# Transformer layer over eight batches: masked attention, layer norms, gated feed-forward

A Trainium2 kernel in raw Bass, and a series of changes to it. Each change is traced through the code, then its result is given.

The kernel runs five engine programs by hand-placed semaphores: SP and ACT issue DMAs, PE multiplies, ACT evaluates Exp, Silu and Gelu, DVE and Pool do the elementwise work. Before the batches, ACT loads the feed-forward weights in pieces through a few `RAW` buffers, rounds them, and sums the low 16 bits of each weight, which later gives `FLAG`. Each of eight batches then takes 16 attention steps (four head groups by four key tiles), with `scores_T` two steps ahead of `values`, and two normalisations that begin among these steps, followed by the feed-forward layers. SBUF tensors are placed at explicit addresses and many share bytes, so each reuse rests on a chain of semaphore counts. PE and SP wait for `flag_set` after the first attention and branch on `FLAG` to a path that reads preloaded weights or one that streams chunks through `WB`.

## The inputs

The reference program's inputs, by name, type and shape:

~~~text
L0_attn_embedded: float32 [8, 512, 256]
L0_attn_Wq: float32 [256, 256]
L0_attn_bq: float32 [256]
L0_attn_Wk: float32 [256, 256]
L0_attn_bk: float32 [256]
L0_attn_Wv: float32 [256, 256]
L0_attn_bv: float32 [256]
L0_attn_gamma: float32 [256]
L0_attn_beta: float32 [256]
L0_ffn_w1_w: float32 [1024, 256]
L0_ffn_w1_s: float32 [1024]
L0_ffn_w2_w: float32 [1024, 256]
L0_ffn_w2_s: float32 [1024]
L0_ffn_h1_w: float32 [1024, 1024]
L0_ffn_h1_s: float32 [1024]
L0_ffn_h2_w: float32 [1024, 1024]
L0_ffn_h2_s: float32 [1024]
L0_ffn_w3_w: float32 [256, 1024]
L0_ffn_w3_s: float32 [256]
~~~

## The kernel

This version passes the check below. Parts that the changes do not touch are left out, as marked.

~~~python
from contextlib import ExitStack
import concourse.bass as bass
from concourse import mybir
F32 = mybir.dt.float32
F32R = mybir.dt.float32r
I32 = mybir.dt.int32
U16 = mybir.dt.uint16
BF16 = mybir.dt.bfloat16
ALU = mybir.AluOpType
ACT = mybir.ActivationFunctionType
AX = mybir.AxisListType
P = 128
B, S, D = 8, 512, 256
H, HD = 16, 16
DH = 1024
QT = S // P
DT = D // P
HT = DH // P
QUAD = 4
NQUAD = H // QUAD
SPLIT = 4 * HD
ROWS = SPLIT + 2
VW = HD + 1
VX = 288
EPS = 1e-5
PIECE = 1024
STAGES = 3
SCALE = 1.0 / float(S) ** 0.5
RSQRT_SEED = float(0x5F3759DF)
TINY = 1e-30
NEWTON = 3
STEPS = NQUAD * QT
RING = 4
LAG = 2
X_AT = 5
SUMMED_AT = 11
MAXES = H * QT // 2
SAFE_SQUARES = 1e34
PAIRS = 2 * H
UNITS = H
X2_CUT = 3 * P
KB = 1024
def build_program(nc, x, xT, wqT, wkT, wvT, bqk, bv, gamma, beta, w1T, w2T, h1T, h2T, scales,
                  w3T, s3, ident, out):
    base = (nc.sbuf_base + 63) // 64 * 64
    top = [base]
    def place(name, shape, dt, at=None):
        size = 4
        for n in shape[1:]:
            size *= n
        where = top[0] if at is None else at
        if at is None:
            top[0] += (size + 31) // 32 * 32
        return nc.alloc_sbuf_tensor_at(name, shape, dt, offset=where)
    def both(name, shape, at=None):
        rounded = place(name, shape, F32R, at)
        return rounded, rounded[:].bitcast(F32)
# ... lines 58 to 62 left out
    WQ = place("wq", [P, DT, D], F32)
    WK = place("wk", [P, DT, D], F32)
    WV = place("wv", [P, DT, D], F32)
    A = top[0]
# ... lines 67 to 69 left out
    Z = place("z", [P, QT, D], F32, A)
    XB = place("x_plus_beta", [P, QT, D], F32, A + 4 * KB)
    PM = place("diag_probs", [P, 2, QUAD, P], F32, A + 24 * KB)
    QKlo, QKlo_f = both("qk_lo", [P, 2 * DT, S], A + 8 * KB)
    QKf = place("qk_full", [P, 2 * DT, S], F32, A + 16 * KB)
    QKhi, QKhi_f = both("qk_hi", [P, 2 * DT, S], A + 24 * KB)
    C = top[0]
    hidC_hi, hidC_hif = both("hidC_hi", [P, HT, S])
    hidC_full = place("hidC_full", [P, HT, S], F32, top[0])
    hidC_lo, hidC_lof = both("hidC_lo", [P, HT, S])
    X2hi, X2hif = both("x2T_hi", [P, DT, S], C)
    X2lo, X2lof = both("x2T_lo", [P, DT, S], C + 4 * KB)
    SIL = place("gate", [P, 2, S], F32, C + 8 * KB)
    PT = place("probsT", [P, RING, QUAD, S], F32, C)
    SQ = place("qk_squares", [P, 2 * DT, S], F32, C + 24 * KB)
    JUNK = place("low_halves", [P, 2, PIECE], BF16, C + 16 * KB)
    XT = place("xT_sb", [P, DT, S], F32)
    ZB = place("z_blocks", [P, HD, 2 * HD], F32)
    ST, ST_f = both("stacks", [P, 2, QUAD, 2, S])
    VXT = place("v_ones", [P, QT, VX], F32)
    X = place("x_tok", [P, QT, D], F32)
    Vm = place("v_negative", [P, QT, D], F32, top[0])
    T1 = place("scaled_y", [P, QT, D], F32, top[0])
    OUT = place("out_tok", [P, QT, D], F32)
    GAM = place("gamma_b", [P, D], F32)
    BET = place("beta_b", [P, D], F32)
    BV = place("bv_b", [P, D], F32)
    S3 = place("s3_b", [P, D], F32)
    ID = place("ident_sb", [P, P], F32)
    MASK = place("mask", [P, P], F32)
    ONE = place("ones_col", [P, 32], F32)
    RAW = [place(f"raw_weights{n}", [P, PIECE], F32, at) for n, at in enumerate((A, A + 4 * KB, top[0]))]
    WB = place("w_chunk", [P, 2, S], F32)
    BQK = place("bqk", [P, 2 * DT], F32)
    SC = place("scales", [P, 4, HT], F32)
    NEGM = place("neg_max", [P, 2, P], F32)
    MROW, MROW_f = both("max_rows", [MAXES, 2, 2, P])
    QSUM = place("qk_square_sums", [P, 2 * DT], F32)
    QSUM1 = place("qk_square_sum", [P, 1], F32)
    TABLE = place("table_loads", [P, 2], F32)
    GRANT = place("guard_skipped", [P, STEPS + 1], F32)
    REC = place("rec", [P, HD], F32)
    STAT = place("stats", [P, QT, 6], F32)
    MV = place("mean_var", [P, QT, 2], F32)
    NV = place("neg_half_var", [P, QT], F32)
    NY = place("rstd", [P, QT], F32)
    NY_i = NY[:].bitcast(I32)
    NT = place("newton_tmp", [P, QT], F32)
    LOST = place("lost", [P, 32], F32)
    LOST1 = place("lost_row", [P, 1], F32)
    ONESF = place("ones_f", [P, 1], F32)
    FLAG = place("inexact", [1, 1], I32)
    UNBOUNDED = place("scores_unbounded", [1, 1], I32)
    assert top[0] <= nc.sbuf_usable_end, top[0] - nc.sbuf_usable_end
    qk_rows = nc.dram_tensor("qk_rows", [4, D, 2, S], F32, kind="Internal").ap()
    max_rows = nc.dram_tensor("max_rows_d", [2, H * QT * P], F32, kind="Internal").ap()
    with ExitStack() as ctx:
        PS = ctx.enter_context(nc.psum_tensor("PS", [P, 8, 512], F32))
        def sem(name):
            return ctx.enter_context(nc.semaphore(name))
        consts_in, qk_w_in, v_w_in, bqk_in = sem("consts_in"), sem("qk_w_in"), sem("v_w_in"), sem("bqk_in")
        piece_in = [sem(f"piece_in{n}") for n in range(STAGES)]
        xT_in, x_in = sem("xT_in"), sem("x_in")
        stack_in = [sem("stack_in0"), sem("stack_in1")]
        chunk_in = [sem("chunk_in0"), sem("chunk_in1")]
        rows_stored, max_stored, out_stored = sem("rows_stored"), sem("max_stored"), sem("out_stored")
        consts_set, masks_set = sem("consts_set"), sem("masks_set")
        w_rounded, lost_summed = sem("w_rounded"), sem("lost_summed")
        lost_row_summed, lost_all_summed = sem("lost_row_summed"), sem("lost_all_summed")
        flag_set = sem("flag_set")
        qk_proj, v_proj = sem("qk_proj"), sem("v_proj")
        qk_biased = sem("qk_biased")
        qk_split = sem("qk_split")
        squared, squares_summed = sem("squared"), sem("squares_summed")
        range_known = sem("range_known")
        v_taken, v_step, v_ready = sem("v_taken"), sem("v_step"), sem("v_ready")
        scored = sem("scored")
# ... lines 147 to 166 left out
        def per_batch(body):
            for b in range(B):
                body(b, b == 0, b == B - 1)
        def after(engine, s, b, n, count):
            value = n * b + count
            if value > 0:
                engine.wait_ge(s, value)
        LOADS_S, LOADS_T = 32, 32
        IN_PER_BATCH = 2 * LOADS_S + 2 * LOADS_T
# ... lines 176 to 178 left out
        def step(layer, m, k):
            return ((layer - 2) * HT + m) * HT + k
        UNIT_AT = {2 + 7 * u + 2 * (u // (UNITS // 2)): u for u in range(UNITS)}
        TURN_AT = {58: 0, 116: 1}
# ... lines 183 to 188 left out
        START_BANKS = (0, 4)
        CHUNKS = 2 * HT + 2 * 2 * HT + QT * 4
# ... lines 191 to 194 left out
        PIECES = [(src, w, k, PIECE // w.shape[2])
                  for src, w in ((w1T, W1), (w2T, W2), (h1T, G1), (h2T, G2), (w3T, W3))
                  for k in range(0, w.shape[1], PIECE // w.shape[2])]
        N_CONSTS = 6
        @block.sync
        def _(sp):
# ... lines 201 to 206 left out
            for t, src in ((GAM, gamma), (BET, beta), (S3, s3)):
                sp.dma_start(t[:], src.rearrange("(a d) -> a d", a=1).to_broadcast([P, D])).then_inc(consts_in, 16)
            def load_stacks(b, group, transposed):
                n, back = 2 * H, 2 * QUAD * (group - 1)
                if group >= 2:
                    if transposed:
                        after(sp, scoredT, b, n, back)
                    else:
                        after(sp, scored, b, UNITS, back // 2)
                elif transposed:
                    after(sp, scored, b, UNITS, back // 2 + UNITS)
                else:
                    after(sp, scoredT, b, n, back)
                if group == 0 and not transposed:
                    after(sp, rows_stored, b, 8 * 16, 8 * 16)
                rows = qk_rows.rearrange("r (d h) a s -> (r d) h a s", d=HD)
                if not transposed:
                    for side in range(2):
                        heads = group * QUAD + 2 * side
                        sp.dma_start(ST_f[side * SPLIT:(side + 1) * SPLIT, group % 2, :, 0, :],
                                     rows[:, heads:heads + 2, :, :].rearrange("p h a s -> p (h a) s")).then_inc(
                                         stack_in[group % 2], 16)
                else:
                    sp.dma_start(ST_f[0:SPLIT, group % 2, :, :, :],
                                 rows[:, group * QUAD:(group + 1) * QUAD, :, :]).then_inc(stack_in[group % 2], 16)
                    if group % 2 == 0:
                        after(sp, max_stored, b, 32, 16 * (group // 2 + 1))
                    sp.dma_start(ST_f[SPLIT:ROWS, group % 2, :, 0, :],
                                 max_rows[:, group * QUAD * S:(group + 1) * QUAD * S].rearrange(
                                     "r (h s) -> r h s", h=QUAD)).then_inc(stack_in[group % 2], 16)
# ... lines 237 to 239 left out
                        after(sp, done, b, 2 * DT, (a + 1) * DT)
                        for r in products[a]:
                            sp.dma_start(qk_rows[r, :, a, :].rearrange("(t p) s -> p t s", p=P),
                                         part[:, a * DT:(a + 1) * DT, :]).then_inc(rows_stored, 16)
            def chunks(b, first, count, source):
                for c in range(first, first + count):
                    after(sp, chunk_used, b, CHUNKS, c - 1)
                    src, shape = source(c - first)
                    sp.dma_start(WB[:, c % 2, 0:shape[0] * shape[1]].rearrange("p (k m) -> p k m", m=shape[1]),
                                 src).then_inc(chunk_in[c % 2], 16)
            def store_max(b, half):
                after(sp, max_split, b, 2, half + 1)
                sp.dma_start(max_rows[:, half * MAXES * P:(half + 1) * MAXES * P].rearrange("r (q p) -> q r p", p=P),
                             MROW_f[:, half, :, :]).then_inc(max_stored, 16)
            def start_attention(b):
                store_max(b, 0)
                load_stacks(b, 0, True)
                store_max(b, 1)
            def feed_forward(b, last, general):
                def hidden(src, m):
                    return lambda c: (src.rearrange("(k p) m -> p k m", p=P)[:, 4 * c:4 * c + 4, m * P:(m + 1) * P], (4, P))
                def head_group(g):
                    if not last:
# ... lines 263 to 291 left out
                load_stacks(0, g, False)
            start_attention(0)
            def attention(b, first, last):
                if not last:
                    after(sp, v_proj, b, QT, QT)
                    sp.dma_start(XT[:], xT[(b + 1) * D:(b + 2) * D, :].rearrange("(t p) s -> p t s", p=P)).then_inc(xT_in, 16)
                load_stacks(b, 1, True)
                load_stacks(b, 2, True)
                after(sp, out_ready, b, QT, 0)
                sp.dma_start(X[:], x[b * S:(b + 1) * S, :].rearrange("(t p) d -> p t d", p=P)).then_inc(x_in, 16)
                if not first:
                    sp.dma_start(out[(b - 1) * S:b * S, :].rearrange("(t p) d -> p t d", p=P), OUT[:]).then_inc(out_stored, 16)
                load_stacks(b, 3, True)
                if not last:
                    store_rows(b + 1)
            def from_first_feed_forward(general):
                def body(b, first, last):
                    if not first:
                        attention(b, first, last)
                    feed_forward(b, last, general)
                per_batch(body)
            attention(0, True, False)
            sp.wait_ge(flag_set, 1)
            inexact = sp.value_load(FLAG[0:1, 0:1], min_val=0, max_val=1)
            with sp.If(inexact):
                from_first_feed_forward(True)
            with sp.Else():
                from_first_feed_forward(False)
# ... lines 320 to 325 left out
        def _(pool):
            nc.gpsimd.memset(MASK[:], 1.0).then_inc(masks_set, 1)
            nc.gpsimd.memset(ONE[:], 0.0).then_inc(masks_set, 1)
            pool.wait_ge(masks_set, 2)
            nc.gpsimd.affine_select(out=MASK[:], in_=MASK[:], compare_op=ALU.is_ge, fill=0.0, base=0,
                                    pattern=[[-1, P]], channel_multiplier=1).then_inc(masks_set, 1)
            nc.gpsimd.memset(ONE[:, HD:HD + 1], 1.0).then_inc(masks_set, 1)
            def low_part(n_before, b, full, hi, lo, m):
                after(pool, hi_done, b, 3 * HT, n_before + m + 1)
                nc.gpsimd.tensor_tensor(lo[:, m, :], full[:, m, :], hi[:, m, :], ALU.subtract).then_inc(lo_done, 1)
            def masks(b, s):
                kt = s % QT
                if s == 0:
                    after(pool, y_done, b, QT, 0)
                after(pool, probs_ready, b, 2 * STEPS, 2 * s + 2)
                after(pool, pv_done, b, STEPS, s - 1)
                nc.gpsimd.tensor_tensor(PM[:, s % 2, :, :], PT[:, s % RING, :, kt * P:(kt + 1) * P],
                                        MASK[:].rearrange("p (a m) -> p a m", a=1).to_broadcast([P, QUAD, P]),
                                        ALU.mult).then_inc(diag_ready, 1)
            def split_qk(b):
                for n in range(2 * DT):
                    after(pool, qk_biased, b, 2 * DT, n + 1)
                    nc.gpsimd.tensor_tensor(QKlo[:, n, :], QKf[:, n, :], QKhi_f[:, n, :],
                                            ALU.subtract).then_inc(qk_split, 1)
            def body(b, first, last):
                for s in range(STEPS):
                    masks(b, s)
                    if s == X_AT:
                        after(pool, x_in, b, 16, 16)
                        if b == 0:
                            pool.wait_ge(lost_summed, len(PIECES))
                        nc.gpsimd.tensor_tensor(XB[:], X[:], BET[:].rearrange("p (a d) -> p a d", a=1).to_broadcast(
                            [P, QT, D]), ALU.add).then_inc(beta_added, 1)
                if not last:
                    split_qk(b + 1)
                for m in range(HT):
                    low_part(0, b, hidA_full, hidA_hif, hidA_lo, m)
                for m in range(HT):
                    low_part(HT, b, hidC_full, hidC_hif, hidC_lo, m)
                for m in range(HT):
                    low_part(2 * HT, b, hidA_full, hidA_hif, hidA_lo, m)
            split_qk(0)
            pool.wait_ge(consts_in, 16 * N_CONSTS)
            per_batch(body)
        @block.scalar
        def _(act):
            def take_x2_hi(b, part):
                after(act, x2_turned, b, 2, part + 1)
                src, dst = x2_part(part)
                nc.scalar.activation(X2hi[:, :, dst], src, ACT.Identity).then_inc(x2_hi_done, 1)
            def bias_qk(b, parts):
                for n in parts:
                    after(act, qk_proj, b, 2 * DT, n + 1)
                    nc.scalar.activation(QKf[:, n, :], PS[:, bank_qk(n), :], ACT.Identity,
                                         bias=BQK[:, n:n + 1])
                    nc.scalar.activation(QKhi[:, n, :], PS[:, bank_qk(n), :], ACT.Identity,
                                         bias=BQK[:, n:n + 1]).then_inc(qk_biased, 1)
            def square_qk(b, n):
                after(act, qk_biased, b, 2 * DT, n + 1)
                nc.scalar.activation(SQ[:, n, :], QKhi_f[:, n, :], ACT.Square,
                                     accum_out=QSUM[:, n:n + 1]).then_inc(squared, 1)
            def load_piece(n):
                src, w, k, kts = PIECES[n]
                act.dma_start(RAW[n % STAGES][:].rearrange("p (k m) -> p k m", k=kts),
                              src.rearrange("(k p) m -> p k m", p=P)[:, k:k + kts, :]).then_inc(piece_in[n % STAGES], 16)
            def round_piece(n):
                _, w, k, kts = PIECES[n]
                act.wait_ge(piece_in[n % STAGES], 16 * (n // STAGES + 1))
                nc.scalar.activation(w[:, k:k + kts, :], RAW[n % STAGES][:].rearrange("p (k m) -> p k m", k=kts),
                                     ACT.Identity).then_inc(w_rounded, 1)
            def sum_lost(n):
                if n >= 2:
                    act.wait_ge(lost_summed, n - 1)
                halves = RAW[n % STAGES][:].bitcast(U16).rearrange("p (m two) -> p m two", two=2)
                nc.scalar.activation(JUNK[:, n % 2, :], halves[:, :, 0], ACT.Identity,
                                     accum_out=LOST[:, n:n + 1]).then_inc(lost_summed, 1)
            def body(b, first, last):
                for s in range(STEPS):
                    for pair in range(2):
                        after(act, scoredT, b, 2 * STEPS, 2 * s + pair + 1)
                        if s >= RING:
                            after(act, pv_done, b, STEPS, s - RING + 1)
                        nc.scalar.activation(PT[:, s % RING, 2 * pair:2 * pair + 2, :],
                                             PS[:, 2 * pair:2 * pair + 2, :], ACT.Exp,
                                             scale=SCALE).then_inc(exp_done, 1)
                if not last:
                    bias_qk(b + 1, range(DT))
                take_x2_hi(b, 0)
                if not last:
                    bias_qk(b + 1, range(DT, 2 * DT))
                take_x2_hi(b, 1)
                nc.scalar.activation(TABLE[:, 0:1], ONESF[:], ACT.Silu)
                for m in range(HT):
                    after(act, ffn1, b, 2 * HT, 2 * m + 1)
                    if m >= 2:
                        after(act, up_done, b, HT, m - 1)
                    nc.scalar.activation(SIL[:, m % 2, :], PS[:, bank1(m, 0), :], ACT.Silu,
                                         scale=SC[:, 0, m:m + 1]).then_inc(gate_done, 1)
                    if m < 2 * DT and not last:
                        square_qk(b + 1, m)
                for layer, full in ((2, hidC_full), (3, hidA_full)):
                    for m in range(HT):
                        after(act, ffn23, b, 2 * HT, (layer - 2) * HT + m + 1)
                        nc.scalar.activation(full[:, m, :], PS[:, bank23(m), :], ACT.Gelu,
                                             scale=SC[:, layer, m:m + 1]).then_inc(gelu_done, 1)
                if not last:
                    nc.scalar.activation(TABLE[:, 1:2], ONESF[:], ACT.Exp)
            act.wait_ge(consts_set, 1)
            nc.scalar.activation(TABLE[:, 0:1], ONESF[:], ACT.Identity)
            act.dma_start(WQ[:], wqT.rearrange("(t p) m -> p t m", p=P)).then_inc(qk_w_in, 16)
            act.dma_start(BQK[:], bqk).then_inc(bqk_in, 16)
            for n in range(STAGES):
                load_piece(n)
            act.wait_ge(bqk_in, 16)
            bias_qk(0, range(2 * DT))
            for n in range(2 * DT):
                square_qk(0, n)
            act.wait_ge(consts_in, 16 * N_CONSTS)
            for n in range(len(PIECES)):
                round_piece(n)
                sum_lost(n)
                if n + STAGES < len(PIECES):
                    act.wait_ge(w_rounded, n + 1)
                    act.wait_ge(lost_summed, n + 1)
                    load_piece(n + STAGES)
            act.wait_ge(lost_summed, len(PIECES))
            per_batch(body)
        @block.vector
        def _(dve):
            nc.vector.memset(ONESF[:], 1.0).then_inc(consts_set, 1)
            nc.vector.memset(ST_f[SPLIT:ROWS, :, :, 1, :], 1.0).then_inc(consts_set, 1)
            nc.vector.memset(VXT[:], 1.0).then_inc(consts_set, 1)
            nc.vector.memset(NEGM[:], 0.0).then_inc(consts_set, 1)
            def take_v(b):
                after(dve, v_proj, b, QT, QT)
                after(dve, pv_done, b, STEPS, 0)
                nc.vector.tensor_tensor(
                    v_part(slice(0, QT)),
                    PS[:, 2:4, :].rearrange("p a (t h e) -> p (a t) h e", t=2, e=HD),
                    BV[:].rearrange("p (a h e) -> p a h e", a=1, e=HD).to_broadcast([P, QT, H, HD]),
                    ALU.add).then_inc(v_taken, 1)
            def v_part(t):
                return VXT[:, t, 0:H * VW].rearrange("p t (h e) -> p t h e", e=VW)[:, :, :, 0:HD]
            def guard_v(b, t):
# ... lines 470 to 472 left out
                v, negative = v_part(slice(t, t + 1)), Vm[:, t:t + 1, :].rearrange("p t (h e) -> p t h e", e=HD)
                nc.vector.tensor_scalar(negative, v, 0.0, None, ALU.min).then_inc(v_step, 1)
                after(dve, v_step, b, QT, t + 1)
                nc.vector.scalar_tensor_tensor(out=v, in0=v, scalar=0.0, in1=negative,
                                               op0=ALU.max, op1=ALU.add).then_inc(v_ready, 1)
            def row_max(b, unit, bank=0):
                i, half = divmod(unit, 2)
                after(dve, scored, b, UNITS, unit + 1)
                for side in range(2):
                    h = i // 2 * QUAD + i % 2 + 2 * side
                    at = h % (H // 2) * QT + 2 * half
                    nc.vector.tensor_reduce(NEGM[:, h // (H // 2), at:at + 2],
                                            PS[:, bank + 2 * side:bank + 2 * side + 2, :], AX.X, ALU.max,
                                            negate=True).then_inc(maxed, 1)
            def sum_squares(b):
                after(dve, squared, b, 2 * DT, 2 * DT)
                nc.vector.tensor_reduce(QSUM1[:], QSUM[:], AX.X, ALU.add).then_inc(squares_summed, 1)
            def split_max(b, half):
                after(dve, max_turned, b, 2, half + 1)
                after(dve, max_stored, b, 32, 0)
                nc.vector.tensor_copy(MROW[:, half, 0, :], PS[0:MAXES, 0, 0:P]).then_inc(max_hi_done, 1)
                if half == 0:
                    nc.vector.tensor_scalar(UNBOUNDED[:], PS[0:1, 0, P:P + 1], SAFE_SQUARES, 0.0,
                                            ALU.is_le, ALU.is_equal).then_inc(range_known, 1)
                after(dve, max_hi_done, b, 2, half + 1)
                nc.vector.tensor_tensor(MROW[:, half, 1, :], PS[0:MAXES, 0, 0:P], MROW_f[:, half, 0, :],
                                        ALU.subtract).then_inc(max_split, 1)
            def guard(b, s, bounded):
                if bounded:
# ... lines 502 to 504 left out
                for pair in range(2):
                    after(dve, exp_done, b, 2 * STEPS, 2 * s + pair + 1)
                    p = PT[:, s % RING, 2 * pair:2 * pair + 2, :]
                    nc.vector.tensor_scalar(p, p, 0.0, None, ALU.max).then_inc(probs_ready, 1)
            def take_z(b, g):
                after(dve, pv_done, b, STEPS, QT * (g + 1))
                nc.vector.transpose(ZB[:], PS[:, 4 + g % 2, :].rearrange("p (r c) -> p c r", c=HD)).then_inc(zT_taken, 1)
                after(dve, zT_taken, b, NQUAD, g + 1)
                nc.vector.tensor_scalar(REC[:].rearrange("p (c e) -> p c e", e=1), ZB[:, :, HD:HD + 1], TINY, None,
                                        ALU.max).then_inc(rec_done, 1)
                after(dve, rec_done, b, 2 * NQUAD, 2 * g + 1)
                nc.vector.reciprocal(REC[:], REC[:]).then_inc(rec_done, 1)
                after(dve, rec_done, b, 2 * NQUAD, 2 * g + 2)
                if b == 0 and g == 0:
                    dve.wait_ge(lost_summed, len(PIECES))
                nc.vector.tensor_tensor(
                    Z[:, g, :].rearrange("p (c e) -> p c e", e=HD), ZB[:, :, 0:HD],
                    REC[:].rearrange("p (c e) -> p c e", e=1).to_broadcast([P, HD, HD]), ALU.mult).then_inc(z_taken, 1)
            def rstd(tiles, step, b, n, count, meanwhile=None):
                done = [count]
                y, nv, t = NY[:, tiles], NV[:, tiles], NT[:, tiles]
                one = tiles.stop - tiles.start == 1
                def then(ins, wait=True):
                    done[0] += 1
                    ins.then_inc(step, 1)
                    if wait:
                        after(dve, step, b, n, done[0])
                then(nc.vector.tensor_scalar(y, MV[:, tiles, 1], EPS, None, ALU.add))
                then(nc.vector.tensor_scalar(nv, y, -0.5, None, ALU.mult), False)
                then(nc.vector.tensor_scalar(NY_i[:, tiles], NY_i[:, tiles], -0.5, RSQRT_SEED, ALU.mult, ALU.add), False)
                if meanwhile is not None:
                    then(meanwhile(), False)
# ... lines 537 to 546 left out
                return done[0]
            def normalize(src, dst, t):
                return nc.vector.tensor_scalar(dst[:, t, :], src[:, t, :], MV[:, t, 0:1], NY[:, t:t + 1],
                                               ALU.subtract, ALU.mult)
            RS1, RS = 3 + 2 * NEWTON, 3 + 3 * NEWTON
            N_NORM = 2 + RS1
            N_TILE = 2 * N_NORM + 3
            N12 = QT * N_TILE
            def norm_steps(b, count):
                n = [count]
                def then(ins, wait=True):
                    n[0] += 1
                    ins.then_inc(norm_step, 1)
                    if wait:
                        after(dve, norm_step, b, N12, n[0])
                return n, then
            def statistics(src, t, b, n, then, meanwhile=None):
                then(nc.vector.bn_stats(STAT[:, t, :], src[:, t, :]))
                nc.vector.memset(NT[:, t:t + 1], 0.0)
                then(nc.vector.bn_aggr(MV[:, t, :], STAT[:, t, :]))
                n[0] = rstd(slice(t, t + 1), norm_step, b, N12, n[0], meanwhile)
            def first_norm(b, t):
                n, then = norm_steps(b, t * N_TILE)
                after(dve, z_taken, b, NQUAD, t + 1)
                if t == 0:
                    after(dve, x_in, b, 16, 16)
                then(nc.vector.tensor_tensor(Z[:, t, :], Z[:, t, :], X[:, t, :], ALU.add))
                statistics(Z, t, b, n, then, lambda: nc.vector.scalar_tensor_tensor(
                    out=Z[:, t, :], in0=Z[:, t, :], scalar=MV[:, t, 0:1], in1=GAM[:], op0=ALU.subtract, op1=ALU.mult))
                if t == 0:
                    after(dve, beta_added, b, 1, 1)
                then(nc.vector.scalar_tensor_tensor(out=X[:, t, :], in0=Z[:, t, :], scalar=NY[:, t:t + 1],
                                                    in1=XB[:, t, :], op0=ALU.mult, op1=ALU.add), False)
                assert n[0] == t * N_TILE + N_TILE - N_NORM
            def second_norm(b, t):
                n, then = norm_steps(b, t * N_TILE + N_TILE - N_NORM)
                after(dve, norm_step, b, N12, n[0])
                statistics(X, t, b, n, then)
                assert n[0] == (t + 1) * N_TILE
                normalize(X, X, t).then_inc(x2_ready, 1)
            def split_x2(b):
                for part in range(2):
                    after(dve, x2_hi_done, b, 2, part + 1)
                    src, dst = x2_part(part)
                    nc.vector.tensor_tensor(X2lo[:, :, dst], src, X2hif[:, :, dst], ALU.subtract).then_inc(x2_split, 1)
            N_LAST = 3 * QT + RS
            def add_y(b, tiles, back=0):
                for t in tiles:
# ... lines 595 to 599 left out
                    after(dve, y_taken, b, QT, t + 1 - QT * back)
                    nc.vector.tensor_tensor(X[:, t, :], X[:, t, :], T1[:, t, :], ALU.add).then_inc(last_step, 1)
                    after(dve, last_step, b, N_LAST, 2 * t + 1 - N_LAST * back)
                    nc.vector.bn_stats(STAT[:, t, :], X[:, t, :]).then_inc(last_step, 1)
# ... lines 604 to 616 left out
            def attention(b, first, bounded):
                for s in range(STEPS):
                    guard(b, s, bounded)
                    if LAG - 1 <= s < LAG + 2 and not first:
                        last_norm(b, (s - LAG + 1,))
                    g, ago = divmod(s - (QT - 1 + LAG), QT)
                    if ago == 0 and g >= 0:
                        take_z(b, g)
                    if ago == 1 and g >= 0:
                        first_norm(b, g)
                    if ago == 2 and g >= 0:
                        second_norm(b, g)
                    if first and s == SUMMED_AT:
                        dve.wait_ge(lost_summed, len(PIECES))
                        nc.vector.tensor_reduce(LOST1[:], LOST[:, 0:len(PIECES)], AX.X, ALU.add).then_inc(lost_row_summed, 1)
                    if first and s == SUMMED_AT + 2:
                        dve.wait_ge(lost_all_summed, 1)
                        nc.vector.tensor_scalar(FLAG[:], PS[0:1, 7, 0:1], 0.0, None, ALU.not_equal).then_inc(flag_set, 1)
                for g in range(NQUAD):
                    last_ago = STEPS - 1 - (QT - 1 + LAG) - QT * g
                    if last_ago < 0:
                        take_z(b, g)
                    if last_ago < 1:
                        first_norm(b, g)
                    if last_ago < 2:
                        second_norm(b, g)
            def body(b, first, last):
                after(dve, range_known, b, 1, 1)
                nc.vector.memset(GRANT[:, STEPS:], 0.0)
                unbounded = dve.value_load(UNBOUNDED[0:1, 0:1], min_val=0, max_val=1)
                with dve.If(unbounded):
                    attention(b, first, False)
                with dve.Else():
                    attention(b, first, True)
                split_x2(b)
                if not last:
                    take_v(b + 1)
                for m in range(HT):
                    after(dve, gate_done, b, HT, m + 1)
                    after(dve, ffn1, b, 2 * HT, 2 * m + 2)
                    if m == 0 and not last:
                        after(dve, qk_split, b, 2 * DT, 4 * DT)
                    if m == 4 and not last:
                        sum_squares(b + 1)
                        after(dve, rows_stored, b, 8 * 16, 16 * 16)
                    nc.vector.scalar_tensor_tensor(out=hidA_full[:, m, :], in0=PS[:, bank1(m, 1), :],
                                                   scalar=SC[:, 1, m:m + 1], in1=SIL[:, m % 2, :],
                                                   op0=ALU.mult, op1=ALU.mult).then_inc(up_done, 1)
                    after(dve, up_done, b, HT, m + 1)
                    nc.vector.tensor_copy(hidA_hi[:, m, :], hidA_full[:, m, :]).then_inc(hi_done, 1)
                for layer, full, hi in ((2, hidC_full, hidC_hi), (3, hidA_full, hidA_hi)):
                    for m in range(HT):
                        if not last:
                            for n in range(step(layer, m, 0), step(layer, m, HT)):
                                if n in TURN_AT:
                                    split_max(b + 1, TURN_AT[n])
                                if n in UNIT_AT:
                                    row_max(b + 1, UNIT_AT[n])
                        after(dve, gelu_done, b, 2 * HT, (layer - 2) * HT + m + 1)
                        nc.vector.tensor_copy(hi[:, m, :], full[:, m, :]).then_inc(hi_done, 1)
                        if not last and layer == 2 and m < QT:
                            guard_v(b + 1, m)
                add_y(b, range(QT - 1))
                if last:
                    last_norm(B)
            dve.wait_ge(consts_in, 16 * N_CONSTS)
            dve.wait_ge(consts_set, 4)
            take_v(0)
            for t in range(QT):
                guard_v(0, t)
            sum_squares(0)
            for half in range(2):
                for unit in range(half * UNITS // 2, (half + 1) * UNITS // 2):
                    row_max(0, unit, START_BANKS[unit % 2])
                split_max(0, half)
            per_batch(body)
        @block.tensor
        def _(pe):
            def project(b, parts):
                after(pe, xT_in, b, 16, 16)
                for n in parts:
                    if n == 0:
                        after(pe, y_taken, b, QT, -QT)
                    if n == DT:
                        after(pe, exp_done, b, 2 * STEPS, 0)
                    w, c = (WQ, WK)[n // DT], n % DT
                    for k in range(DT):
                        ins = nc.tensor.matmul(PS[:, bank_qk(n), :], w[:, k, c * P:(c + 1) * P], XT[:, k, :],
                                               start=(k == 0), stop=(k == DT - 1))
                    ins.then_inc(qk_proj, 1)
# ... lines 707 to 735 left out
            def keep_warm(bank, products):
                for _ in range(products):
                    nc.tensor.matmul(PS[:, bank, :], W1[:, 0, 0:P], W1[:, 0, 0:512], start=True, stop=True)
            def turn_max(b, half, pairs):
                after(pe, maxed, b, PAIRS, pairs)
                if half == 0:
                    after(pe, squares_summed, b, 1, 1)
                    nc.tensor.matmul(PS[0:1, 0, P:P + 1], QSUM1[:], ONESF[:], start=True, stop=True)
                nc.tensor.transpose(PS[:, 0, 0:P], NEGM[:, half, :], ID[:]).then_inc(max_turned, 1)
            def scores_T(b, s):
                g, kt = divmod(s, QT)
                if kt == 0:
                    after_stack(pe, b, g, True)
                for pair in range(2):
                    if s:
                        after(pe, exp_done, b, 2 * STEPS, 2 * s + pair - 1)
                    else:
                        after(pe, max_split, b, 2, 2)
                        after(pe, maxed, b, PAIRS, PAIRS)
                    for j in (2 * pair, 2 * pair + 1):
                        ins = nc.tensor.matmul(PS[:, j, :], ST[0:ROWS, g % 2, j, 1, kt * P:(kt + 1) * P],
                                               ST[0:ROWS, g % 2, j, 0, :], start=True, stop=True)
                    ins.then_inc(scoredT, 1)
            def values(b, s):
                g, kt = divmod(s, QT)
                bank = 4 + g % 2
                if kt == 0:
                    if g < 2:
                        after(pe, y_taken, b, QT, g - 1)
                    else:
                        after(pe, zT_taken, b, NQUAD, g - 1)
                after(pe, probs_ready, b, 2 * STEPS, 2 * s + 2)
                after(pe, v_ready, b, QT, QT)
                lo, hi = kt * P, (kt + 1) * P
                for j in range(QUAD):
                    nc.tensor.matmul(PS[32 * j:32 * j + 32, bank, lo:S], ONE[:, 0:32],
                                     PT[:, s % RING, j, lo:S], start=(kt == 0), stop=False,
                                     skip_group_check=True)
                if kt:
                    for j in range(QUAD):
                        h = g * QUAD + j
                        nc.tensor.matmul(PS[32 * j:32 * j + 32, bank, 0:lo], VXT[:, kt, VW * h:VW * h + 32],
                                         PT[:, s % RING, j, 0:lo], start=False, stop=False,
                                         skip_group_check=True)
                after(pe, diag_ready, b, STEPS, s + 1)
                for j in range(QUAD):
                    h = g * QUAD + j
                    ins = nc.tensor.matmul(PS[32 * j:32 * j + HD, bank, lo:hi], VXT[:, kt, VW * h:VW * h + HD],
                                           PM[:, s % 2, j, :], start=False, stop=(kt == QT - 1),
                                           skip_group_check=True)
                ins.then_inc(pv_done, 1)
# ... lines 787 to 798 left out
            def feed_forward(b, last, general):
                chunk = [0]
                def beside(n):
# ... lines 802 to 805 left out
                    if n in UNIT_AT:
                        row_scores(b + 1, UNIT_AT[n], behind_turn=UNIT_AT[n] == UNITS // 2)
                def product(out, kts, weights, data, when, signal, per_chunk, swapped=False, meanwhile=None):
                    for k in range(kts):
                        if meanwhile is not None:
# ... lines 811 to 829 left out
                    if general:
                        nc.tensor.drain().then_inc(chunk_used, 1)
                for m in range(HT):
                    for which, w in ((0, W1), (1, W2)):
# ... lines 834 to 867 left out
            for half in range(2):
                for unit in range(half * UNITS // 2, (half + 1) * UNITS // 2):
                    row_scores(0, unit, behind_turn=unit == UNITS // 2, banks=START_BANKS)
                if half == 1:
                    pe.wait_ge(w_rounded, 1)
                    after(pe, maxed, 0, PAIRS, PAIRS - 2)
                    keep_warm(START_BANKS[UNITS % 2], 5)
                turn_max(0, half, (half + 1) * H)
            keep_warm(4, 3)
            for s in range(LAG):
                scores_T(0, s)
                keep_warm(4, 2)
            pe.wait_ge(masks_set, 4)
            def attention(b):
                for s in range(LAG, STEPS):
                    scores_T(b, s)
                    values(b, s - LAG)
                    if b == 0 and s - LAG == SUMMED_AT:
                        pe.wait_ge(lost_row_summed, 1)
                        nc.tensor.matmul(PS[0:1, 7, 0:1], LOST1[:], ONESF[:], start=True, stop=True).then_inc(lost_all_summed, 1)
                for s in range(STEPS - LAG, STEPS):
                    values(b, s)
            def next_projections(b, last):
                if not last:
                    project(b + 1, range(DT))
                else:
                    keep_warm(7, 8)
                turn_x2(b, 0, last)
                if not last:
                    project(b + 1, range(DT, 2 * DT))
                    project_v(b + 1, range(QT - 1))
                else:
                    keep_warm(7, 32)
                turn_x2(b, 1, last)
                if not last:
                    project_v(b + 1, range(QT - 1, QT))
                else:
                    keep_warm(7, 4)
            def from_first_feed_forward(general):
                def body(b, first, last):
                    if not first:
                        attention(b)
                    next_projections(b, last)
                    feed_forward(b, last, general)
                per_batch(body)
            attention(0)
            pe.wait_ge(flag_set, 1)
            inexact = pe.value_load(FLAG[0:1, 0:1], min_val=0, max_val=1)
            pe.wait_ge(w_rounded, len(PIECES))
            with pe.If(inexact):
                from_first_feed_forward(True)
            with pe.Else():
                from_first_feed_forward(False)
_INS = {
# ... lines 922 to 925 left out
def kernel(L0_attn_embedded, L0_attn_Wq, L0_attn_bq, L0_attn_Wk, L0_attn_bk, L0_attn_Wv, L0_attn_bv,
# ... lines 927 to 932 left out
    def turned(w):
        return np.ascontiguousarray(np.asarray(w).T)
# ... lines 935 to 953 left out
    args = {name: nc.dram_tensor(name + "_dram", shape, F32, kind="ExternalInput").ap()
            for name, shape in _INS.items()}
    args["out"] = nc.dram_tensor("out_dram", (B * S, D), F32, kind="ExternalOutput").ap()
# ... lines 957 to 960 left out
~~~

## The check

Each version is built for the chip and then run in the instruction-level simulator with its race detector on. The run must end, and the outputs must be finite and agree with the reference within bounds. A version can fail by a data race (a PSUM bank conflict among them), a semaphore race, a deadlock, NaN or inf, wrong values, a read of memory that it has not written, or a refusal by the build. The simulator fills memory that was never written with NaN and refuses most reads of bytes that still belong to an earlier tile.

## Change 1, to the kernel above

~~~diff
--- before.py
+++ after.py
@@ -246,7 +246,7 @@
                     after(sp, chunk_used, b, CHUNKS, c - 1)
                     src, shape = source(c - first)
                     sp.dma_start(WB[:, c % 2, 0:shape[0] * shape[1]].rearrange("p (k m) -> p k m", m=shape[1]),
-                                 src).then_inc(chunk_in[c % 2], 16)
+                                 src.bitcast(F32)).then_inc(chunk_in[c % 2], 16)
             def store_max(b, half):
                 after(sp, max_split, b, 2, half + 1)
                 sp.dma_start(max_rows[:, half * MAXES * P:(half + 1) * MAXES * P].rearrange("r (q p) -> q r p", p=P),
@@ -352,8 +352,6 @@
                     masks(b, s)
                     if s == X_AT:
                         after(pool, x_in, b, 16, 16)
-                        if b == 0:
-                            pool.wait_ge(lost_summed, len(PIECES))
                         nc.gpsimd.tensor_tensor(XB[:], X[:], BET[:].rearrange("p (a d) -> p a d", a=1).to_broadcast(
                             [P, QT, D]), ALU.add).then_inc(beta_added, 1)
                 if not last:
~~~

The change views the chunk source as F32 through `src.bitcast(F32)` in `chunks`, and takes away the Pool engine's first-batch wait on `lost_summed` before it writes `XB`. Two things are to be checked: whether the bitcast source still names the elements that each `WB` transfer needs, and whether every access to the `RAW` buffer that shares bytes with `XB` is complete before `XB` is written.

`chunks` sends each source from SP into `WB`, which is placed as F32. `args` declares every DRAM argument with `F32`, and the internal `qk_rows` and `max_rows` are F32 as well. Viewing a 4-byte type as that same type keeps offsets, steps and counts, so each transfer names the same elements.

`XB` sits at `A + 4 * KB` and takes 4 KB, exactly the bytes of `RAW[1]`. Those bytes are filled by `load_piece`, read by `round_piece`, and read last by `sum_lost`, which adds 1 to `lost_summed`. ACT passes `act.wait_ge(lost_summed, len(PIECES))` before `per_batch(body)`, so every Exp follows every sum. The rounding reads stand earlier in ACT's queue, which the Trainium skill's page "PSUM — Partial Sum Buffer" describes as strict FIFO.

Pool writes `XB` after `masks(0, 5)`, where `after(pool, pv_done, b, STEPS, s - 1)` needs 4. The fourth `pv_done` comes from `values(0, 3)`, issued behind `scores_T(0, 5)` and its wait for `exp_done` of 10. The deleted wait was already implied by that chain.

Verdict: it passes the check.

Result: the version passed the check.

## Change 2, on top of change 1

~~~diff
--- before.py
+++ after.py
@@ -87,9 +87,11 @@
     ZB = place("z_blocks", [P, HD, 2 * HD], F32)
     ST, ST_f = both("stacks", [P, 2, QUAD, 2, S])
     VXT = place("v_ones", [P, QT, VX], F32)
+    RAW2_AT = top[0]
     X = place("x_tok", [P, QT, D], F32)
     Vm = place("v_negative", [P, QT, D], F32, top[0])
     T1 = place("scaled_y", [P, QT, D], F32, top[0])
+    RAW = [place("raw_weights0", [P, PIECE], F32, top[0])]
     OUT = place("out_tok", [P, QT, D], F32)
     GAM = place("gamma_b", [P, D], F32)
     BET = place("beta_b", [P, D], F32)
@@ -98,8 +100,9 @@
     ID = place("ident_sb", [P, P], F32)
     MASK = place("mask", [P, P], F32)
     ONE = place("ones_col", [P, 32], F32)
-    RAW = [place(f"raw_weights{n}", [P, PIECE], F32, at) for n, at in enumerate((A, A + 4 * KB, top[0]))]
+    RAW.append(place("raw_weights1", [P, PIECE], F32, top[0]))
     WB = place("w_chunk", [P, 2, S], F32)
+    RAW.append(place("raw_weights2", [P, PIECE], F32, RAW2_AT))
     BQK = place("bqk", [P, 2 * DT], F32)
     SC = place("scales", [P, 4, HT], F32)
     NEGM = place("neg_max", [P, 2, P], F32)
@@ -246,7 +249,7 @@
                     after(sp, chunk_used, b, CHUNKS, c - 1)
                     src, shape = source(c - first)
                     sp.dma_start(WB[:, c % 2, 0:shape[0] * shape[1]].rearrange("p (k m) -> p k m", m=shape[1]),
-                                 src.bitcast(F32)).then_inc(chunk_in[c % 2], 16)
+                                 src).then_inc(chunk_in[c % 2], 16)
             def store_max(b, half):
                 after(sp, max_split, b, 2, half + 1)
                 sp.dma_start(max_rows[:, half * MAXES * P:(half + 1) * MAXES * P].rearrange("r (q p) -> q r p", p=P),
@@ -298,6 +301,8 @@
                 load_stacks(b, 1, True)
                 load_stacks(b, 2, True)
                 after(sp, out_ready, b, QT, 0)
+                if first:
+                    sp.wait_ge(lost_summed, len(PIECES))
                 sp.dma_start(X[:], x[b * S:(b + 1) * S, :].rearrange("(t p) d -> p t d", p=P)).then_inc(x_in, 16)
                 if not first:
                     sp.dma_start(out[(b - 1) * S:b * S, :].rearrange("(t p) d -> p t d", p=P), OUT[:]).then_inc(out_stored, 16)
@@ -513,8 +518,6 @@
                 after(dve, rec_done, b, 2 * NQUAD, 2 * g + 1)
                 nc.vector.reciprocal(REC[:], REC[:]).then_inc(rec_done, 1)
                 after(dve, rec_done, b, 2 * NQUAD, 2 * g + 2)
-                if b == 0 and g == 0:
-                    dve.wait_ge(lost_summed, len(PIECES))
                 nc.vector.tensor_tensor(
                     Z[:, g, :].rearrange("p (c e) -> p c e", e=HD), ZB[:, :, 0:HD],
                     REC[:].rearrange("p (c e) -> p c e", e=1).to_broadcast([P, HD, HD]), ALU.mult).then_inc(z_taken, 1)
~~~

The change places the three `RAW` buffers over `OUT`, `WB` and `X`, moves the first-batch wait on `lost_summed` from `take_z` to the load of `X`, and drops the bitcast in `chunks`. Two things are to be checked: whether `guard_v`'s use of `Vm` is ordered against every access to `RAW[0]`, and whether every access to `RAW[2]` is complete before `X` is loaded.

`Vm`, `RAW[0]` and `OUT` are all placed at the `top[0]` that follows `X`, and each takes 4 KB, so they share every byte. ACT issues `load_piece(0)` in its start-up and reads `RAW[0]` in `round_piece` and `sum_lost` for pieces 0, 3, 6 and so on. Those reads wait on `piece_in[0]` and on ACT's own `lost_summed`. DVE calls `guard_v(0, t)` four times in its start-up; each call writes a quarter of `Vm` as `negative` and reads it back. DVE's remaining printed wait on `lost_summed`, at `s == SUMMED_AT`, stands behind these calls. `guard_v` itself is unchanged from the version it starts from, where `Vm` and `RAW` shared no byte.

The two engines therefore use the same bytes in one stretch. A piece lands in `RAW[0]`, DVE writes `Vm` over it, and ACT's next read of `RAW[0]` meets bytes that belong to `Vm`. A chip could round wrong weights.

`RAW[2]` lies on `X`. SP loads `X` behind `sp.wait_ge(lost_summed, len(PIECES))`, after every `sum_lost`, so that place holds.

Verdict: it reads memory that it has not written, or goes out of bounds.

Result: the version read memory that it had not written, or went out of bounds.

~~~text
RuntimeError: Attempt to read data for sbuf tensor raw_weights0_82 (id: 39) accessed memory that's potentially conflicting with
  - v_negative_80 (line 54, 
~~~

## Change 3, to the kernel above

~~~diff
--- before.py
+++ after.py
@@ -87,9 +87,11 @@
     ZB = place("z_blocks", [P, HD, 2 * HD], F32)
     ST, ST_f = both("stacks", [P, 2, QUAD, 2, S])
     VXT = place("v_ones", [P, QT, VX], F32)
+    RAW2_AT = top[0]
     X = place("x_tok", [P, QT, D], F32)
     Vm = place("v_negative", [P, QT, D], F32, top[0])
     T1 = place("scaled_y", [P, QT, D], F32, top[0])
+    RAW = [place("raw_weights0", [P, PIECE], F32, top[0])]
     OUT = place("out_tok", [P, QT, D], F32)
     GAM = place("gamma_b", [P, D], F32)
     BET = place("beta_b", [P, D], F32)
@@ -298,6 +300,8 @@
                 load_stacks(b, 1, True)
                 load_stacks(b, 2, True)
                 after(sp, out_ready, b, QT, 0)
+                if first:
+                    sp.wait_ge(lost_summed, len(PIECES))
                 sp.dma_start(X[:], x[b * S:(b + 1) * S, :].rearrange("(t p) d -> p t d", p=P)).then_inc(x_in, 16)
                 if not first:
                     sp.dma_start(out[(b - 1) * S:b * S, :].rearrange("(t p) d -> p t d", p=P), OUT[:]).then_inc(out_stored, 16)
@@ -352,8 +356,6 @@
                     masks(b, s)
                     if s == X_AT:
                         after(pool, x_in, b, 16, 16)
-                        if b == 0:
-                            pool.wait_ge(lost_summed, len(PIECES))
                         nc.gpsimd.tensor_tensor(XB[:], X[:], BET[:].rearrange("p (a d) -> p a d", a=1).to_broadcast(
                             [P, QT, D]), ALU.add).then_inc(beta_added, 1)
                 if not last:
@@ -515,8 +517,6 @@
                 after(dve, rec_done, b, 2 * NQUAD, 2 * g + 1)
                 nc.vector.reciprocal(REC[:], REC[:]).then_inc(rec_done, 1)
                 after(dve, rec_done, b, 2 * NQUAD, 2 * g + 2)
-                if b == 0 and g == 0:
-                    dve.wait_ge(lost_summed, len(PIECES))
                 nc.vector.tensor_tensor(
                     Z[:, g, :].rearrange("p (c e) -> p c e", e=HD), ZB[:, :, 0:HD],
                     REC[:].rearrange("p (c e) -> p c e", e=1).to_broadcast([P, HD, HD]), ALU.mult).then_inc(z_taken, 1)
~~~

The change places a new `raw_weights0` over `OUT`, records the address of `X` in `RAW2_AT`, and replaces Pool's wait on `lost_summed` and the one in `take_z` with one before the first load of `X`. Two things are to be checked: whether the load of `X` follows the last access to `RAW[2]`, and whether `RAW[0]` and `Vm` share an address and so need an order against each other.

`RAW = [place("raw_weights0", [P, PIECE], F32, top[0])]` is added after `T1`, but the unchanged line `RAW = [place(f"raw_weights{n}", ...` stands further down and binds `RAW` again. The buffers in use are therefore at `A`, at `A + 4 * KB` and under `WB`. `RAW2_AT` is never used, so `RAW[2]` shares no byte with `X`. The load of `X` follows `sp.wait_ge(lost_summed, len(PIECES))` in any case. That wait cannot block: `load_stacks(0, 2, True)` before it needs `scoredT` of 8, which needs Exps that ACT issues after the same count.

The tensor laid on `Vm` and `OUT` is never accessed, and the live `RAW[0]` at `A` is apart from `Vm`, so no order between them is needed.

The deleted waits guarded `Z` on `RAW[0]` and `XB` on `RAW[1]`. `take_z(0, 0)` waits for `pv_done` of 4; `values(0, 3)` raises it behind `scores_T(0, 5)`, which waits for `exp_done` of 10, and ACT's Exps follow all sums. `XB` waits for `x_in` of 16, raised by the guarded load. Both reuses stay ordered.

Verdict: it passes the check.

Result: the version passed the check.
